# A change to a kernel

A Trainium2 kernel in Tile. Each change is traced through the code before it is run; then its result is given, and at the end why.

## The inputs

The reference program's inputs, by name, type and shape:

~~~text
x: float32 [625, 1024]
src: int32 [20000]
dst: int32 [20000]
edge_type_2: int32 [20000]
L0_gnn_ln_weight: float32 [1024]
L0_gnn_W_rel: float32 [2, 1024, 286]
L0_gnn_W_root: float32 [1024, 286]
L0_gnn_conv_bias: float32 [286]
L0_gnn_wo_weight: float32 [286, 1024]
L0_ffn_rW: float32 [1024, 8]
L0_ffn_rb: float32 [8]
L0_ffn_W1: float32 [8, 1024, 256]
L0_ffn_b1: float32 [8, 256]
L0_ffn_W2: float32 [8, 256, 1024]
L0_ffn_b2: float32 [8, 1024]
L0_ffn_sW1: float32 [2, 1024, 256]
L0_ffn_sb1: float32 [2, 256]
L0_ffn_sW2: float32 [2, 256, 1024]
L0_ffn_sb2: float32 [2, 1024]
~~~

## The kernel

This version passes the check below. Parts that the changes do not touch are left out, as marked.

~~~python
from contextlib import ExitStack
import concourse.bass as bass
import concourse.tile as tile
from concourse import mybir
from concourse._compat import with_exitstack
from concourse.masks import make_identity
F32 = mybir.dt.float32
F16 = mybir.dt.float16
BF16 = mybir.dt.bfloat16
I32 = mybir.dt.int32
I16 = mybir.dt.int16
AF = mybir.ActivationFunctionType
ALU = mybir.AluOpType
AX = mybir.AxisListType
N = 625
D = 1024
E = 20000
R = 2
F = 286
# ... lines 20 to 22 left out
TP = 125
NT = N // TP
KD = D // 128
EP = 125
EC = E // EP
# ... lines 28 to 32 left out
DEG = E // N
SLACK = 384
LOW = [max(0, (EP * c - SLACK) // DEG) for c in range(EC)]
SPAN = (EP - 1 + 2 * SLACK) // DEG + 2
GROUPS = (4,) * 4 + (8,) * 18
assert sum(GROUPS) == EC and LOW[-1] + SPAN >= N
QC = 32
NJ = 11
# ... lines 41 to 46 left out
NM = 5
FK = 96
NFK = 3
# ... lines 50 to 76 left out
):
    nc = tc.nc
    const = ctx.enter_context(tc.tile_pool(name="const", bufs=1))
    big = ctx.enter_context(tc.tile_pool(name="big", bufs=1))
# ... lines 81 to 84 left out
    def ps_acc(name):
        return psum.tile([128, 512], F32, tag="acc", name=name, bufs=5)
    def ps_mm(name):
        return psum.tile([128, 512], F32, tag="mm", name=name, bufs=3)
# ... lines 89 to 96 left out
    xh = big.tile([TP, NT, D], F32, name="xh")
# ... lines 98 to 114 left out
    gbig = gnn.enter_context(tc.tile_pool(name="gbig", bufs=1))
    oneh = gnn.enter_context(tc.tile_pool(name="oneh", bufs=5))
    grow = gnn.enter_context(tc.tile_pool(name="grow", bufs=2))
    wg = gbig.tile([128, KD, R + 1, F], F32, name="wg")
# ... lines 119 to 133 left out
    KEYS = R * N
    iota = const.tile([128, KEYS], F16, name="iota")
    nc.gpsimd.iota(iota, pattern=[[1, KEYS]], base=0, channel_multiplier=0,
                   allow_small_or_imprecise_dtypes=True)
    ident = const.tile([128, 128], F32, name="ident")
    make_identity(nc, ident)
    lower = const.tile([TP, NE, NE], F32, name="lower")
    nc.gpsimd.iota(lower, pattern=[[1, NE], [-1, NE]], base=0, channel_multiplier=0,
                   allow_small_or_imprecise_dtypes=True)
# ... lines 143 to 145 left out
    key = const.tile([EP, EC], F32, name="key")
    nc.vector.scalar_tensor_tensor(key, ety_i, float(N), dst_i, op0=ALU.mult, op1=ALU.add)
# ... lines 148 to 182 left out
    nT = big.tile([128, KD, N], F32, tag="actT", name="nT")
    def to_columns(t, row, colT, scaled):
        for g in range(2):
            p = ps_mm(f"p_t{g}_{t}")
            pv = p[:, : 4 * TP].rearrange("p (k n) -> p k n", k=4)
            for k in range(4):
                at = (4 * g + k) * 128
                nc.tensor.transpose(pv[:, k, :], row[:, at : at + 128], ident[:TP, :TP])
            o = colT[:, 4 * g : 4 * g + 4, t * TP : (t + 1) * TP]
            if scaled:
                w = vT[:, 4 * g : 4 * g + 4][:, :, None].to_broadcast([128, 4, TP])
                nc.vector.tensor_mul(o, pv, w)
            else:
                nc.scalar.copy(o, pv)
    CT = gbig.tile([128, NM, KEYS], F32, name="CT")
    PASSES = [(0, 418), (418, 418), (836, KEYS - 836)]
    def count_pass(i, between):
        c0, cn = PASSES[i]
        accs = [ps_acc(f"cnt_{i}_{m}") for m in range(NM)]
        for c in range(EC):
            oh_s = oneh.tile([EP, NM * 128], F16, tag="oh_s", name=f"ohs_{i}_{c}")
            nc.vector.tensor_scalar(oh_s, iota[:EP, : NM * 128], srcf[:, c : c + 1], None,
                                    op0=ALU.is_equal)
            oh_k = oneh.tile([EP, 418], F16, tag="oh_k", name=f"ohk_{i}_{c}")
# ... lines 207 to 221 left out
    def project():
        for m in range(NM):
            n = rows_of[m]
            for r in range(R):
                p = ps_mm(f"p_rel_{m}_{r}")
                for k in range(KD):
                    nc.tensor.matmul(p[:n, :F], nT[:, k, m * 128 : m * 128 + n], wg[:, k, r, :],
                                     start=(k == 0), stop=(k == KD - 1))
                nc.scalar.copy(P[:n, m, r, :F], p[:n, :F])
        for d in range(NT):
            p = ps_mm(f"p_root_{d}")
            for k in range(KD):
                nc.tensor.matmul(p[:TP, :F], nT[:, k, d * TP : (d + 1) * TP], wg[:, k, R, :],
                                 start=(k == 0), stop=(k == KD - 1))
            nc.vector.tensor_add(agg[:, d, :], p[:TP, :F], cb)
    def aggregate(d, r):
        p = ps_mm(f"p_agg_{d}_{r}")
        at = r * N + d * TP
# ... lines 240 to 260 left out
    def output_proj(d):
        p = ps_mm(f"p_elT_{d}")
        pv = p[:FK, : NFK * TP].rearrange("p (k n) -> p k n", k=NFK)
# ... lines 264 to 267 left out
        for s in range(2):
            cols = slice(s * 512, (s + 1) * 512)
            p = ps_acc(f"p_y_{d}_{s}")
            for k in range(NFK):
                n = FK if k < NFK - 1 else FL
                nc.tensor.matmul(p[:TP, :], eT[:n, k, :], wo_t[:n, k, cols],
                                 start=(k == 0), stop=(k == NFK - 1))
            nc.vector.tensor_add(xh[:, d, cols], xh[:, d, cols], p[:TP, :])
        h2 = rows.tile([TP, D], F32, tag="h", name=f"h2_{d}")
        layernorm(xh[:, d, :], h2, f"ln2_{d}")
        h2s[d] = h2
    def between0(c):
        t, at = divmod(c, EC // NT)
        if at == 8:
            norms(t)
        if at == 24:
            if t == 0:
                transpose_vec()
            to_columns(t, hns[t], nT, True)
    count_pass(0, between0)
    project()
# ... lines 289 to 294 left out
    def gate(d):
        p = ps_mm(f"p_gate_{d}")
# ... lines 297 to 300 left out
    for s in range(NT + 4):
# ... lines 302 to 306 left out
        if 0 <= s - 4 < NT:
            to_columns(s - 4, h2s[s - 4], h2T, False)
    gnn.close()
    hid = ctx.enter_context(tc.tile_pool(name="hid", bufs=2))
# ... lines 311 to 314 left out
    def route():
        full = [TP, NT, NE, NE]
        other = gates[:, :, None, :].to_broadcast(full)
        own = gates[:, :, :, None].to_broadcast(full)
        above = const.tile(full, F32, name="above")
        equal = const.tile(full, F32, name="equal")
        nc.vector.tensor_tensor(above, other, own, op=ALU.is_gt)
        nc.vector.tensor_tensor(equal, other, own, op=ALU.is_equal)
        nc.vector.tensor_mul(equal, equal, lower[:, None, :, :].to_broadcast(full))
# ... lines 324 to 330 left out
        wide = [TP, NT, NE]
        nc.vector.tensor_sub(ex, gates, top[:, :, None].to_broadcast(wide))
# ... lines 333 to 339 left out
        nc.vector.tensor_mul(w[:, :, NS:], ex, inv[:, :, None].to_broadcast(wide))
    def output_biases():
        for a, b in ((0, 3), (3, NT)):
            p = ps_mm(f"p_wT_{a}")
            for d in range(a, b):
                nc.tensor.transpose(p[: NS + NE, (d - a) * TP : (d - a + 1) * TP], w[:, d, :],
                                    ident[:TP, :TP])
            nc.vector.tensor_copy(wT[:, a * TP : b * TP], p[: NS + NE, : (b - a) * TP])
        for d in range(NT):
            for s in range(2):
                cols = slice(s * 512, (s + 1) * 512)
                p = ps_acc(f"p_b2_{d}_{s}")
                nc.tensor.matmul(p[:TP, :], wT[:, d * TP : (d + 1) * TP], b2x[:, cols],
                                 start=True, stop=True)
                nc.vector.tensor_add(xh[:, d, cols], xh[:, d, cols], p[:TP, :])
    hTs = {}
    CUTS = ((0, 313), (313, N))
    def expert_in(i):
        w1, _ = loaded[i]
        hT = hid.tile([128, HK, N], F32, tag="hT", name=f"hT_{i}")
        for t in range(HK):
            b = KD + i * HK + t
            for a, z in CUTS:
                p = ps_mm(f"p_h_{i}_{t}_{a}")
# ... lines 364 to 366 left out
                nc.scalar.activation(hT[:, t, a:z], p[:, : z - a], AF.Gelu, bias=vT[:, b : b + 1])
        hTs[i] = hT
    def expert_out(i, store):
        _, w2 = loaded[i]
        for d in range(NT):
            for s in range(2):
                cols = slice(s * 512, (s + 1) * 512)
                p = ps_acc(f"p_o_{i}_{d}_{s}")
                for k in range(HK):
                    nc.tensor.matmul(p[:TP, :], hTs[i][:, k, d * TP : (d + 1) * TP], w2[:, k, cols],
                                     start=(k == 0), stop=(k == HK - 1))
                nc.vector.scalar_tensor_tensor(xh[:, d, cols], p[:TP, :], w[:, d, i : i + 1],
                                               xh[:, d, cols], op0=ALU.mult, op1=ALU.add)
                if store:
                    nc.gpsimd.dma_start(out[d * TP : (d + 1) * TP, cols], xh[:, d, cols])
# ... lines 382 to 392 left out
def sparse_kernel(
    ctx: ExitStack,
    tc: tile.TileContext,
    flag,
    x: bass.AP,
    src: bass.AP,
    dst: bass.AP,
    edge_type: bass.AP,
    ln_w: bass.AP,
    W_rel: bass.AP,
    W_root: bass.AP,
# ... lines 404 to 416 left out
):
    nc = tc.nc
    def pool(stack, name, bufs=1, side="left", **kw):
        return stack.enter_context(tc.tile_pool(name=name, bufs=bufs, side=side,
# ... lines 421 to 423 left out
    banks_of = ExitStack()
    psum, nacc = [banks_of.enter_context(tc.tile_pool(name="psum", bufs=1, space=bass.MemoryType.PSUM))], [3]
    dram = ctx.enter_context(tc.tile_pool(name="dram", bufs=1, space=bass.MemoryType.DRAM))
    h2d = dram.tile([N, D], F32, name="h2d")
    x1d = dram.tile([N, D], F32, name="x1d")
    yt = dram.tile([2 * YB, D], F32, name="yt")
    def ps_acc(name):
        return psum[0].tile([128, 512], F32, tag="acc", name=name, bufs=nacc[0])
    def ps_mm(name):
        return psum[0].tile([128, 512], F32, tag="mm", name=name, bufs=3)
    def bcast_rows(v, parts):
        return bass.AP(tensor=v.tensor, offset=v.offset, ap=[[0, parts], [1, v.shape[0]]])
    gnn = ExitStack()
    gbig = pool(gnn, "gbig")
    gsum = pool(gnn, "gsum")
    rows = pool(gnn, "rows", NT)
    grow = pool(gnn, "grow", 2)
    cnts = ExitStack()
    cbig = pool(cnts, "cbig")
    crow = pool(cnts, "crow", 2)
    front = ExitStack()
    fbig = pool(front, "fbig", side="right")
    oneh = pool(front, "oneh", 8, side="right")
# ... lines 447 to 455 stand in the diff
    lnw = fbig.tile([KD, 128], F32, name="lnw")
    nc.scalar.dma_start(lnw, ln_w.rearrange("(k p) -> k p", p=128))
    xh = gsum.tile([128, NT, D], F32, name="xh")
    wg = fbig.tile([128, KD, R + 1, F], F32, name="wg")
# ... lines 460 to 469 stand in the diff
        nc.sync.dma_start(xh[r, NT - 1, :], x[(NT - 1) * TP + r.start : (NT - 1) * TP + r.stop, :])
    for r in range(R):
        load_w(r, W_rel[r])
    low = fbig.tile([EH, 2, 2], F32, name="low")
    nc.gpsimd.iota(low[:, 0], pattern=[[EP, 2]], base=-SLACK, channel_multiplier=2 * EP,
                   allow_small_or_imprecise_dtypes=True)
    ident = const.tile([128, 128], F32, name="ident")
    make_identity(nc, ident)
    iota = fbig.tile([128, 128], F16, name="iota")
    nc.gpsimd.iota(iota, pattern=[[1, 128]], base=0, channel_multiplier=0,
                   allow_small_or_imprecise_dtypes=True)
    KR = 2 * SPAN
    onec = const.tile([128, 1], F32, name="onec")
# ... lines 483 to 489 left out
    nc.gpsimd.iota(lower, pattern=[[1, NE], [-1, NE]], base=0, channel_multiplier=0,
                   allow_small_or_imprecise_dtypes=True)
    below = const.tile([TP, TP], F16, name="below")
    nc.gpsimd.iota(below, pattern=[[1, TP]], base=0, channel_multiplier=-1,
                   allow_small_or_imprecise_dtypes=True)
    it = const.tile([TP, 128], F16, name="it")
    nc.gpsimd.iota(it, pattern=[[1, 128]], base=0, channel_multiplier=0,
                   allow_small_or_imprecise_dtypes=True)
    tid = const.tile([TP, 2, NT], F16, name="tid")
    nc.gpsimd.iota(tid, pattern=[[YB, 2], [TP, NT]], base=1, channel_multiplier=1,
# ... lines 500 to 503 left out
    for half in range(2):
        for i, (step, base) in enumerate(((1, NQ), (2, half), (2, 0))):
            nc.gpsimd.iota(kt[:, i, half * NH2 : (half + 1) * NH2], pattern=[[step, NH2]], base=base,
                           channel_multiplier=0, allow_small_or_imprecise_dtypes=True)
    nc.gpsimd.iota(kt[:, 0, 2 * NH2 :], pattern=[[1, NQ]], base=0, channel_multiplier=0,
                   allow_small_or_imprecise_dtypes=True)
    kq = const.tile([1, 4], F32, name="kq")
    nc.gpsimd.iota(kq, pattern=[[1, 4]], base=0, channel_multiplier=0, allow_small_or_imprecise_dtypes=True)
    nc.vector.memset(onec, 1.0)
    epsc = {}
    for i, eps in enumerate((LN_EPS, T5_EPS)):
# ... lines 515 to 529 left out
    nc.gpsimd.tensor_add(join, ident[:, :QC], ident[:, QC : 2 * QC])
    for i in (2, 3):
        nc.gpsimd.tensor_add(join, join, ident[:, QC * i : QC * (i + 1)])
    bd = dram.tile([3, NS + NE, D], F32, name="bd")
    nc.gpsimd.dma_start(bd[:, :NS, :], bass.AP(tensor=sb2.tensor, offset=sb2.offset,
                                               ap=[[0, 3], [D, NS], [1, D]]))
    nc.gpsimd.dma_start(bd[:, NS:, :], bass.AP(tensor=b2.tensor, offset=b2.offset,
                                               ap=[[0, 3], [D, NE], [1, D]]))
    b23 = const.tile([3 * QC, D], BF16, name="b23")
    def bias_parts():
        b2x = io.tile([3 * QC, D], F32, tag="io", name="b2x")
# ... lines 541 to 543 left out
        b2h = rt.tile([3 * QC, D], BF16, name="b2h")
        for j in range(3):
            with tc.issue_after(named.ins):
                nc.vector.tensor_copy(b2h, b2x)
            nc.scalar.copy(b23[j * QC : (j + 1) * QC], b2h[j * QC : (j + 1) * QC])
# ... lines 549 to 553 left out
    wo_t = gbig.tile([128, 2, D], F32, name="wo_t")
    FL = F - 256
    nc.sync.dma_start(wo_t, wo[:256].rearrange("(t p) m -> p t m", p=128))
    wo_r = gbig.tile([2 * QC, 512], F32, name="wo_r")
    for s in range(2):
        nc.sync.dma_start(wo_r[s * QC : s * QC + FL], wo[256:, s * 512 : (s + 1) * 512])
    nc.vector.tensor_scalar(low[:, 1], low[:, 0], 1.0 / DEG, 0.5 / DEG - 0.5, op0=ALU.mult, op1=ALU.add)
    nc.vector.tensor_scalar(low[:, 1], low[:, 1], ROUND, -ROUND, op0=ALU.add, op1=ALU.add)
    nc.vector.tensor_scalar(low[:, 1], low[:, 1], 0.0, 2.0, op0=ALU.max, op1=ALU.mult)
    SP_, KW_, VV_ = range(3)
    cols = fbig.tile([EP, 3, EC, 2], F16, name="cols")
    def edge_columns():
        rowf = fbig.tile([EH, 2, 2 * EP], F32, name="rowf")
        two = [EH, 2, EP]
        nc.vector.tensor_tensor(rowf[:, 0].rearrange("c (j p) -> c j p", j=2),
                                rows_i["ety"].rearrange("c (j p) -> c j p", j=2),
# ... lines 570 to 595 stand in the diff
        p = ps_mm("p_deg")
        nc.tensor.matmul(p[:1, : R * NT], onec[:TP], deg, start=True, stop=True)
        nc.vector.tensor_reduce(flagf[:, 0:1], p[:1, : R * NT], axis=AX.X, op=ALU.add)
        nc.vector.tensor_scalar(flagf[:, 0:1], flagf[:, 0:1], float(E), None, op0=ALU.not_equal)
    def rsqrt(v, eps, name, n=1):
        c = small.tile([TP, 4, NT], F32, tag="rsq", name=name)
        c = [c[:, i, :n] for i in range(4)]
        with ExitStack() as order:
            if n == 2:
                order.enter_context(tc.issue_after(second[1].ins))
            nc.scalar.activation(c[3], v, AF.Sqrt, bias=epsc[eps])
        nc.vector.reciprocal(c[0], c[3])
        nc.vector.scalar_tensor_tensor(c[1], v, eps, c[0], op0=ALU.add, op1=ALU.mult)
        nc.vector.scalar_tensor_tensor(c[2], c[1], -0.5, c[0], op0=ALU.mult, op1=ALU.mult)
        r = small.tile([TP, NT], F32, tag="rsqo", name=name + "o")[:, :n]
        nc.vector.scalar_tensor_tensor(r, c[2], 1.5, c[0], op0=ALU.add, op1=ALU.mult)
        return r
    def layernorm(row, h, name):
        st = small.tile([TP, 2, 6], F32, tag="st", name=name + "s")
        for s in range(2):
            nc.vector.bn_stats(st[:, s, :], row[:, s * 512 : (s + 1) * 512])
# ... lines 617 to 619 left out
        nc.vector.tensor_scalar(h, row, mv[:, 0:1], rstd, op0=ALU.subtract, op1=ALU.mult)
    vT = const.tile([128, NV], F32, name="vT")
    lT = const.tile([128, KD], F32, name="lT")
    def transpose_lnw():
        p = ps_mm("p_lnw")
        nc.tensor.transpose(p[:, :KD], lnw, ident[:KD, :KD])
        nc.scalar.copy(lT, p[:, :KD])
    def transpose_vec():
        p = ps_mm("p_vec")
        nc.tensor.transpose(p[:, :NV], vec, ident[:NV, :NV])
        nc.vector.tensor_copy(vT, p[:, :NV])
    hs = {}
    mv = const.tile([TP, NT, 2], F32, name="mv1")
    rstd = const.tile([TP, NT], F32, name="rstd")
    sc2 = const.tile([TP, 2, NT], F32, name="sc2")
# ... lines 635 to 650 stand in the diff
        return last
    def scales(a, b):
        n = b - a
        var = mv[:, a:b, 1]
        nc.vector.tensor_copy(rstd[:, a:b], rsqrt(var, LN_EPS, f"ln1_{a}", n))
        ms = small.tile([TP, NT], F32, tag="ms", name=f"ms_{a}")
        nc.vector.tensor_mul(ms[:, :n], var, rstd[:, a:b])
        nc.vector.tensor_mul(ms[:, :n], ms[:, :n], rstd[:, a:b])
        r = rsqrt(ms[:, :n], T5_EPS, f"t5_{a}", n)
        nc.vector.tensor_mul(sc2[:, 0, a:b], r, rstd[:, a:b])
        nc.vector.tensor_mul(sc2[:, 1, a:b], sc2[:, 0, a:b], sixteenth[:, a:b])
    def add_h(t):
        nc.vector.scalar_tensor_tensor(xh[:TP, t, :], hs[t], rstd[:, t : t + 1], xh[:TP, t, :],
                                       op0=ALU.mult, op1=ALU.add)
    evicted, second = [], []
    nT = fbig.tile([128, KD, N], F32, name="nT")
    def to_columns(t, row, colT, scaled):
        for g in range(2):
            p = ps_mm(f"p_t{g}_{t}")
            pv = p[:, : 4 * TP].rearrange("p (k n) -> p k n", k=4)
            for k in range(4):
                at = (4 * g + k) * 128
                nc.tensor.transpose(pv[:, k, :], row[:, at : at + 128], ident[:TP, :TP])
            o = colT[:, 4 * g : 4 * g + 4, t * TP : (t + 1) * TP]
            if scaled and g:
                v = nc.vector.tensor_mul(o, pv, lT[:, 4:8][:, :, None].to_broadcast([128, 4, TP]))
            elif scaled:
                for k in range(4):
                    a = nc.scalar.activation(o[:, k, :], pv[:, k, :], AF.Copy, scale=lT[:, k : k + 1])
            else:
                nc.scalar.copy(o, pv)
        if scaled and t == 0:
            evicted.extend((a, v))
    CT = cbig.tile([TP, NT, R * N], BF16, name="CT")
    def count_out(d, n, acc):
        xi = crow.tile([TP, R * WD], I32, tag="xi", name=f"xi_{d}")[:, : R * n]
        nc.scalar.activation(xi, acc[:, : R * n], AF.Copy, scale=256.0)
        five = [TP, NT, R * n]
        ct = crow.tile([TP, NT, R * WD], I32, tag="ct", name=f"ct_{d}")[:, :, : R * n]
        nc.vector.tensor_tensor(ct, xi[:, None, :].to_broadcast(five),
                                mask[:, :, None].to_broadcast(five), op=ALU.bitwise_and)
        for r in range(R):
            nc.scalar.copy(CT[:, :, r * N + d : r * N + d + n], ct.rearrange("p t (d r) -> p t d r", r=R)[:, :, :, r])
    nil = fbig.tile([1, 512], BF16, name="nil")
# ... lines 695 to 724 stand in the diff
                for b, end in enumerate(ends):
                    base = ends[b - 1] if b else 0
                    f, t = max(a, base), min(z, end)
                    if f >= t:
                        continue
                    first = b == len(accs)
                    if first:
                        accs.append(psum[0].tile([128, 512], F32, tag="cnt", name=f"cnt_{b}", bufs=2))
                        nc.tensor.matmul(accs[b], nil[:, :128], nil, start=True, stop=False)
                    last = c == EC - 1 or R * LOW[c + 1] >= end
                    nc.tensor.matmul(accs[b][:, f - base : t - base], oh_s[:, i, :], oh_k[:, i, f - a : t - a],
                                     start=False, stop=last)
                    if last:
                        for d in range(DB * b, min(DB * (b + 1), NT)):
                            for h in range(0, TP, WD):
                                count_out(d * TP + h, min(WD, TP - h), accs[b][:TP, R * (d * TP + h) - base :])
                between(c)
            c0 += g
    P = cbig.tile([TP, NT, R, 3, F + 1], BF16, name="P")
# ... lines 744 to 747 left out
    def project(i):
        r, m = divmod(i, NT)
        r = (r - 1) % (R + 1)
        p = ps_acc(f"p_pr_{m}_{r}")
        for k in range(KD):
            nc.tensor.matmul(p[:TP, :F], nT[:, k, m * TP : (m + 1) * TP], wg[:, k, r, :],
                             start=(k == 0), stop=(k == KD - 1))
        if r < R:
            rest = crow.tile([TP, F], F32, tag="rest", name=f"rest_{m}_{r}")
            nc.scalar.activation(rest, p[:TP, :F], AF.Copy, scale=sc2[:, 1, m : m + 1])
            parts = [P[:, m, r, i, :F] for i in range(3)]
            for i in range(2):
                nc.scalar.copy(parts[i], rest)
                nc.vector.tensor_sub(parts[2] if i else rest, rest, parts[i])
        else:
            nc.vector.scalar_tensor_tensor(agg[:, m, :], p[:TP, :F], sc2[:, 0, m : m + 1], cb,
                                           op0=ALU.mult, op1=ALU.add)
    def aggregate(d, r):
        p = ps_mm(f"p_agg_{d}_{r}")
        at = r * N + d * TP
# ... lines 768 to 771 left out
        nc.scalar.copy(deg[:, R * d + r : R * d + r + 1], p[:TP, F : F + 1])
# ... lines 773 to 775 left out
        nc.vector.scalar_tensor_tensor(agg[:, d, :], p[:TP, :F], inv[:, 1:2], agg[:, d, :],
                                       op0=ALU.mult, op1=ALU.add)
    els = {}
    def elu(d):
# ... lines 780 to 787 left out
        nc.scalar.copy(el[:, 256 + QC : F + QC], el[:, 256:F])
        els[d] = el
    eTs = {}
    def elu_columns(d):
        p = ps_mm(f"p_elT_{d}")
        pv = p[:, : 3 * TP].rearrange("p (k n) -> p k n", k=3)
        eT = grow.tile([128, 3, TP], F32, tag="eT", name=f"eT_{d}", bufs=NT)
        for k in range(3):
            n = min(128, 256 + 2 * QC - k * 128)
            nc.tensor.transpose(pv[:n, k, :], els[d][:, k * 128 : k * 128 + n], ident[:TP, :TP])
        nc.scalar.copy(eT[:, :2], pv[:, :2])
        nc.scalar.copy(eT[: 2 * QC, 2], pv[: 2 * QC, 2])
        eTs[d] = eT
    h2s = {}
    def output_proj(d):
        eT = eTs[d]
        ps = [ps_acc(f"p_y_{d}_{s}") for s in range(2)]
        for s in range(2):
            for k in range(2):
                nc.tensor.matmul(ps[s][:TP, :], eT[:, k, :], wo_t[:, k, s * 512 : (s + 1) * 512],
                                 start=(k == 0), stop=False)
        for s in range(2):
            r = slice(s * QC, s * QC + FL)
            nc.tensor.matmul(ps[s][:TP, :], eT[r, 2, :], wo_r[r], start=False, stop=True)
        for s in range(2):
            at = slice(s * 512, (s + 1) * 512)
            nc.vector.tensor_add(xh[:TP, d, at], xh[:TP, d, at], ps[s][:TP, :])
        h2 = rows.tile([TP, D], F32, tag="h", name=f"h2_{d}")
        layernorm(xh[:TP, d, :], h2, f"ln2_{d}")
        h2s[d] = h2
        for g in PARTS:
            at = slice(d * TP + g.start, d * TP + g.stop)
            nc.gpsimd.dma_start(h2d[at, :], h2[g, :])
            nc.gpsimd.dma_start(x1d[at, :], xh[g, d, :])
    def warm(n):
# ... lines 823 to 840 stand in the diff
        for a in range(2):
            to = bass.AP(tensor=yt.tensor, offset=yt.offset + (a * YB + 1) * D, ap=[[D, 128], [128 * D, NT], [1, D]])
# ... lines 843 to 853 stand in the diff
        at(c, aggregate, d, 0)
    for i in range(2):
        at(EC - 1, project, 12 + i)
        at(EC - 1, aggregate, 2 + i, 0)
    at(EC - 1, project, 14)
    at(EC - 1, aggregate, NT - 1, 0)
    for d in range(NT - 1):
        at(EC - 1, aggregate, d, 1)
        at(EC - 1, elu, d)
        if d > 1:
            at(EC - 1, elu_columns, d - 2)
    def between(c):
        for f, args in after[c]:
# ... lines 867 to 872 stand in the diff
    psum[0] = ctx.enter_context(tc.tile_pool(name="psum2", bufs=1, space=bass.MemoryType.PSUM))
    nacc[0] = 5
    in_w = ExitStack()
    w1a = pool(in_w, "w1a", side="right").tile([128, NE, KD, H], F32, name="w1a")
    def load_w1(es):
        for e in es:
            nc.sync.dma_start(w1a[:, e], W1[e].rearrange("(k p) h -> p k h", p=128))
    load_w1(range(2))
    sh_in = ExitStack()
    for s in range(NT + 2):
        if s == 0:
            aggregate(NT - 1, 1)
            elu(NT - 1)
            elu_columns(NT - 3)
            check()
            cnts.close()
# ... lines 889 to 899 left out
        if 0 <= s - 2 < NT:
            to_columns(s - 2, h2s[s - 2], h2T, False)
    gnn.close()
    hid = pool(ctx, "hid")
    io = pool(ctx, "io", 3)
    w2a = pool(ctx, "w2a").tile([128, NE, HK, D], F32, name="w2a")
# ... lines 906 to 910 left out
    def gate():
        p = ps_mm("p_gate")
        last = NT - 1
        for at in range(2):
            for k in range(KD // (3 * at + 1)):
                for i in range(4):
                    c, t = (2 * i + k, last) if at else (k, i)
# ... lines 918 to 922 left out
        p = ps_mm("p_gr")
        nc.tensor.transpose(p[:TP, :128], gT[:, 0, :], ident)
        nc.tensor.matmul(p[:TP, 128 : 128 + QC], gT[:, 1, :], join, start=True, stop=True)
        pv = p[:TP, : NT * QC].rearrange("p (t e) -> p t e", t=NT)
        nc.vector.tensor_copy(gates, pv[:, :, :NE])
    w = const.tile([TP, NT, NS + NE], F32, name="w")
    wT = hid.tile([3 * QC, N], BF16, name="wT")
    sel = const.tile([TP, NT, NE], F16, name="sel")
    wide = [TP, NT, NE]
    def route():
        full = [TP, NT, NE, NE]
        other = gates[:, :, None, :].to_broadcast(full)
        own = gates[:, :, :, None].to_broadcast(full)
# ... lines 936 to 938 left out
        nc.vector.tensor_tensor(above, other, own, op=ALU.is_gt)
        nc.vector.tensor_tensor(equal, other, own, op=ALU.is_equal)
        nc.vector.tensor_mul(equal, equal, lower[:, None, :, :].to_broadcast(full))
        nc.vector.tensor_add(above, above, equal)
        cnt = const.tile(wide, F32, name="cnt")
# ... lines 944 to 947 left out
        ex = const.tile(wide, F32, name="ex")
        nc.vector.tensor_sub(ex, gates, top[:, :, None].to_broadcast(wide))
# ... lines 950 to 956 left out
        nc.vector.tensor_mul(w[:, :, NS:], ex, inv[:, :, None].to_broadcast(wide))
    shT = hid.tile([128, NS, HK, N], F32, name="shT")
    def shared_in(i, t):
        b = KD + i * HK + t
        for a, z in CUTS:
            p = ps_acc(f"p_sh_{i}_{t}_{a}")
# ... lines 963 to 965 left out
            nc.scalar.activation(shT[:, i, t, a:z], p[:, : z - a], AF.Gelu, bias=vT[:, b : b + 1])
    wab = const.tile([TP, 2, NT], F32, name="wab")
    tok = const.tile([128, NJ], I32, name="tok")
    row = const.tile([128, NJ], I32, name="row")
    ej = const.tile([1, nt + 4], I32, name="ej")
    def slots():
        nc.vector.tensor_scalar(below, below, 0.0, None, op0=ALU.is_gt)
        ones = const.tile([TP, TP], F16, name="ones")
        nc.vector.memset(ones, 1.0)
        p = ps_mm("p_rank")
# ... lines 976 to 979 left out
        for t in range(NT - 1):
            nc.tensor.matmul(rank[:, t + 1 :, :], ones,
                             sel[:, t][:, None, :].to_broadcast([TP, NT - 1 - t, NE]),
                             start=False, stop=(t == NT - 2))
        q = ps_mm("p_load")
        for t in range(NT):
            nc.tensor.matmul(q[:TP, :NE], ones, sel[:, t], start=(t == 0), stop=(t == NT - 1))
        ti = const.tile([TP, 4, NE], I32, name="ti")
        nc.vector.tensor_scalar(ti[:, 3], q[:TP, :NE], float(QS - 1), None, op0=ALU.add)
        nc.vector.tensor_scalar(ti[:, 0], ti[:, 3], 7, None, op0=ALU.arith_shift_right)
        nc.vector.tensor_scalar(ti[:, 1], ti[:, 3], 6, 1, op0=ALU.arith_shift_right, op1=ALU.bitwise_and)
        nc.vector.tensor_scalar(ti[:, 2], ti[:, 3], 5, 1, op0=ALU.arith_shift_right, op1=ALU.bitwise_and)
        sc = const.tile([TP, 4, 3, 2 * NE], F32, name="sc")
        nc.vector.memset(sc, 0.0)
        nc.vector.tensor_copy(sc[:, 0, :, NE:], ti[:, :3])
        for i, s in enumerate((1, 2, 4)):
# ... lines 996 to 1004 left out
        nc.vector.tensor_scalar(taken[:, 1:2], taken[:, 0:1], -128.0, float(NJ * 128), op0=ALU.mult, op1=ALU.add)
        own = const.tile([TP, 5, NE], F32, name="own")
        nc.vector.tensor_scalar(own[:, 0], whole, 128.0, None, op0=ALU.mult)
        nc.vector.scalar_tensor_tensor(own[:, 1], half, float(HS), own[:, 0], op0=ALU.mult, op1=ALU.add)
        nc.vector.scalar_tensor_tensor(own[:, 2], base_q, float(QS), own[:, 1], op0=ALU.mult, op1=ALU.subtract)
        nc.vector.tensor_scalar(own[:, 2], own[:, 2], float(NH2 * 128), None, op0=ALU.add)
        nc.vector.scalar_tensor_tensor(own[:, 3], base_h, float(HS), own[:, 0], op0=ALU.mult, op1=ALU.subtract)
        nc.vector.tensor_scalar(own[:, 4], base_w, 128.0, float(NM2 * 128), op0=ALU.mult, op1=ALU.add)
        nc.vector.tensor_sub(own[:, 4], own[:, 4], own[:, 3])
        nc.vector.tensor_sub(own[:, 3], own[:, 3], own[:, 2])
        pos = const.tile(wide, F32, name="pos")
        nc.vector.tensor_tensor(pos, rank, own[:, 2][:, None, :].to_broadcast(wide), op=ALU.add)
        for i in range(2):
            inside = const.tile(wide, F32, name=f"inside_{i}")
            nc.vector.tensor_tensor(inside, rank, own[:, 1 - i][:, None, :].to_broadcast(wide), op=ALU.is_lt)
            nc.vector.tensor_mul(inside, inside, own[:, 3 + i][:, None, :].to_broadcast(wide))
            nc.vector.tensor_add(pos, pos, inside)
        gone = const.tile(wide, F32, name="gone")
        nc.vector.scalar_tensor_tensor(gone, pos, float(NJ * 128), taken[:, 1:2, None].to_broadcast(wide),
                                       op0=ALU.is_ge, op1=ALU.mult)
        nc.vector.tensor_sub(pos, pos, gone)
        m = const.tile([TP, 2, NT, NE], F32, name="m")
        nc.vector.scalar_tensor_tensor(m[:, 0], pos, -4096.0, sel, op0=ALU.add, op1=ALU.mult)
# ... lines 1028 to 1032 left out
        nc.vector.tensor_tensor(m, m, ab[:, :, :, None].to_broadcast(both_), op=ALU.is_equal)
        nc.vector.tensor_mul(m, m, w[:, None, :, NS:].to_broadcast(both_))
# ... lines 1035 to 1072 left out
        for at in (0, NH2):
# ... lines 1074 to 1093 left out
    def weights_T():
        nc.vector.tensor_scalar(w[:, :, NS:], w[:, :, NS:], float(NS), None, op0=ALU.mult)
# ... lines 1096 to 1106 left out
        for a, b in ((0, 3), (3, NT)):
            p = ps_mm(f"p_wT_{a}")
            for d in range(a, b):
                nc.tensor.transpose(p[: 3 * QC, (d - a) * TP : (d - a + 1) * TP], part[:, d, :],
                                    ident[:TP, :TP])
# ... lines 1112 to 1119 left out
    sh_in.close()
    mid = pool(ctx, "mid")
    hjT = mid.tile([128, NJ, HK, 128], F32, name="hjT")
    xts = ExitStack()
    xt = pool(xts, "xt", 2, side="right")
    _, e_of = nc.values_load_multi_w_load_instructions(
        ej, engines=[mybir.EngineType.PE, mybir.EngineType.Activation], min_val=0, max_val=NE - 1,
# ... lines 1127 to 1134 left out
    def fetch(j):
        xs = io.tile([128, D], F32, tag="io", name=f"xs_{j}")
# ... lines 1137 to 1140 left out
        for g in range(2):
            p = ps_acc(f"p_x{g}_{j}")
            for k in range(4):
                at = (4 * g + k) * 128
                nc.tensor.transpose(p[:, k * 128 : (k + 1) * 128], xs[:, at : at + 128], ident)
            o = t_[:, 4 * g : 4 * g + 4, :]
            pv = p.rearrange("p (k n) -> p k n", k=4)
            if g:
                nc.vector.tensor_copy(o, pv)
            else:
                copied = nc.scalar.copy(o, pv)
        xsT[j] = t_
        for jj, a, e in copies.get(j, ()):
            w1m[jj, a] = xt.tile([128, 1, KD, H], F32, tag="w1m", bufs=3, name=f"w1m_{jj}_{a}")
            with tc.issue_after(copied.ins):
                for k in range(0, KD, 2):
                    nc.scalar.copy(w1m[jj, a][:, :, k : k + 2], w1a[:, bass.ds(e, 1), k : k + 2])
    def expert_in(j):
        p = ps_mm(f"p_h_{j}")
# ... lines 1160 to 1168 left out
    def expert_mid(j):
        p = ps_mm(f"p_hT_{j}")
        for t in range(HK):
            nc.tensor.transpose(p[:, t * 128 : (t + 1) * 128], p_hs[j][:, t * 128 : (t + 1) * 128], ident)
        for t in range(HK):
            for a, b, e in parts(j):
                nc.scalar.activation(hjT[:, j, t, a:b], p[:, t * 128 + a : t * 128 + b], AF.Gelu,
                                     bias=bT[:, bass.ds(e, 1), t])
# ... lines 1177 to 1188 left out
    xts.close()
    in_w.close()
    late = pool(ctx, "late", side="right")
    sw2 = late.tile([128, NS, HK, D], F32, name="sw2")
    for i in range(NS):
        nc.sync.dma_start(sw2[:, i], sW2[i].rearrange("(k p) d -> p k d", p=128))
    x1 = late.tile([TP, NT, D], F32, name="x1")
# ... lines 1196 to 1200 left out
    for j in ORDER:
        for a, _, e in parts(j)[1:]:
            for k in range(HK):
                w2m[j, a, k] = gat.tile([128, D], F32, tag="y", name=f"w2m_{j}_{a}_{k}")
                nc.scalar.copy(w2m[j, a, k][:, None, :], w2a[:, bass.ds(e, 1), k, :])
    sent = []
    for n, j in enumerate(ORDER):
        y = gat.tile([128, D], F32, tag="y", name=f"ys_{j}")
        for s in range(2):
            at = slice(s * 512, (s + 1) * 512)
            p = ps_acc(f"p_yj_{j}_{s}")
            for k in range(HK):
                for a, b, e in parts(j):
                    made = nc.tensor.matmul(p[a:b], hjT[:, j, k, a:b],
# ... lines 1215 to 1218 left out
            else:
                nc.scalar.copy(y[:, at], p)
        sent.append(nc.gpsimd.indirect_dma_start(
            out=yt, out_offset=bass.IndirectOffsetOnAxis(ap=row[:, j : j + 1], axis=0), in_=y, in_offset=None,
            bounds_check=2 * YB - 1, oob_is_err=False))
        for s in sent[:-1]:
            tc.declare_no_dep(sent[-1].ins, s.ins, reason="rows of different slots")
    gs = {}
    for d in range(NT):
        for a in range(2):
            at = a * YB + 1 + d * TP
            gs[d, a] = gat.tile([128, D], F32, tag="y", name=f"g_{d}_{a}")
# ... lines 1231 to 1233 left out
    def add(*args):
        with ExitStack() as order:
            if added:
                order.enter_context(tc.issue_after(added[-1].ins))
            added.append(nc.vector.scalar_tensor_tensor(*args, op0=ALU.mult, op1=ALU.add))
# ... lines 1239 to 1241 left out
    def store(d, at):
        for g, eng in zip(PARTS, (nc.sync, nc.scalar)):
            eng.dma_start(out[d * TP + g.start : d * TP + g.stop, at], x1[g, d, at])
    banks = 0
    for d in range(NT):
# ... lines 1247 to 1249 left out
        own = slice(d * TP, (d + 1) * TP)
        for at in ((0, 512), (512, D)) if d < NT - 1 else ((0, 512), (512, 768), (768, D)):
            n = at[1] - at[0]
            at = slice(*at)
            p = (ps_mm if banks % 8 > 4 else ps_acc)(f"p_o_{d}_{at.start}")
            banks += 1
            with tc.issue_after(made.ins):
                for i in range(NS):
                    for k in range(HK):
                        nc.tensor.matmul(p[:TP, :n], shT[:, i, k, own], sw2[:, i, k, at],
                                         start=(i == 0 and k == 0), stop=False)
                nc.tensor.matmul(p[:TP, :n], wT[:, own], b23[:, at], start=False, stop=True)
            add(x1[:, d, at], p[:TP, :n], 1.0 / NS, x1[:, d, at])
            if d == NT - 1:
                store(d, at)
        if d < LATE:
            add_experts(d)
        if d < NT - 1:
            store(d, slice(0, D))
def gnn_ffn_kernel(tc, *args):
    nc = tc.nc
    with tc.tile_pool(name="flags", bufs=1) as flags:
        flag = flags.tile([1, 1], I32, name="flag")
        sparse_kernel(tc, flag, *args)
        off = nc.values_load(flag, min_val=0, max_val=EC * 4 + 1)
        with tc.If(off > 0):
            dense_kernel(tc, *args)
_INS = [
    "x", "src", "dst", "edge_type_2", "L0_gnn_ln_weight", "L0_gnn_W_rel", "L0_gnn_W_root",
    "L0_gnn_conv_bias", "L0_gnn_wo_weight", "L0_ffn_rW", "L0_ffn_rb", "L0_ffn_W1", "L0_ffn_b1",
    "L0_ffn_W2", "L0_ffn_b2", "L0_ffn_sW1", "L0_ffn_sb1", "L0_ffn_sW2", "L0_ffn_sb2",
]
_OUTS = [((N, D), "float32")]
def kernel(**inputs):
    import numpy as _np
    import concourse.bacc as _bacc
    import concourse.tile as _tile
    from concourse import mybir as _mybir
    from concourse.bass_utils import run_bass_kernel_spmd as _run
    nc = _bacc.Bacc("TRN2", target_bir_lowering=False, num_devices=1)
    arrays, args = {}, []
    for name in _INS:
        a = _np.ascontiguousarray(inputs[name])
        arrays[f"in_{name}_dram"] = a
        args.append(nc.dram_tensor(f"in_{name}_dram", a.shape, _mybir.dt.from_np(a.dtype), kind="ExternalInput").ap())
    for i, (shape, dtype) in enumerate(_OUTS):
        dt = _mybir.dt.from_np(_np.dtype(dtype))
        args.append(nc.dram_tensor(f"out_{i}_dram", shape, dt, kind="ExternalOutput").ap())
# ... lines 1298 to 1301 left out
~~~

## The check

Each version is built for the chip and then run in the instruction-level simulator with its race detector on. The run must end, and the outputs must be finite and agree with the reference within bounds. A version can fail by a data race, a semaphore race, a deadlock, NaN or inf, wrong values, a read of memory that it has not written, or a refusal by the build. The simulator fills memory that was never written with NaN and refuses most reads of bytes that still belong to an earlier tile. Tile gives a tile its slot at its first write; tiles of one tag take their slots in the order in which the code first writes them, while other ready work may be reordered; a deadlock over slots is found when the kernel is built.

## Change 1, to the kernel above

~~~diff
--- before.py
+++ after.py
@@ -447,9 +447,9 @@
     PARTS = (slice(0, 112), slice(112, TP))
     EH = EC // 2
     rows_i = {}
-    for name, v, eng in (("ety", edge_type, nc.sync), ("dst", dst, nc.scalar), ("src", src, nc.sync)):
+    for name, v in (("ety", edge_type), ("dst", dst), ("src", src)):
         ti = fbig.tile([EH, 2 * EP], I32, name=f"{name}_i")
-        eng.dma_start(ti, v.rearrange("(c p) -> c p", p=2 * EP))
+        nc.scalar.dma_start(ti, v.rearrange("(c p) -> c p", p=2 * EP))
         rows_i[name] = ti
     NV = KD + (NS + NE) * HK
     vec = fbig.tile([NV, 128], F32, name="vec")
@@ -460,10 +460,13 @@
     def load_x(t, n):
         nc.sync.dma_start(xh[:, t : t + n, :], bass.AP(tensor=x.tensor, offset=x.offset + t * TP * D,
                                                        ap=[[D, 128], [TP * D, n], [1, D]]))
-    def load_w(r, w):
-        nc.sync.dma_start(wg[:, :, r, :], w.rearrange("(k p) f -> p k f", p=128))
-    load_x(0, 1)
-    load_w(R, W_root)
+    def load_w(r, w, *ks):
+        for k in ks or (slice(0, KD),):
+            nc.sync.dma_start(wg[:, k, r, :], w.rearrange("(k p) f -> p k f", p=128)[:, k])
+    HALVES = [slice(s * 512, (s + 1) * 512) for s in range(2)]
+    for s in HALVES:
+        nc.sync.dma_start(xh[:, 0, s], x[:128, s])
+    load_w(R, W_root, slice(0, KD // 2), slice(KD // 2, KD))
     load_x(1, 1)
     load_x(2, 2)
     for r in PARTS:
@@ -570,26 +573,25 @@
                                 low[:, 1][:, :, None].to_broadcast(two), op=ALU.subtract)
         nc.vector.scalar_tensor_tensor(rowf[:, 1], rows_i["dst"], float(R), rowf[:, 0],
                                        op0=ALU.mult, op1=ALU.add)
-        nc.vector.tensor_copy(rowf[:, 0], rows_i["src"])
-        p = ps_mm("p_edge")
-        pv = p[:EP, : 2 * EC].rearrange("p (a j c) -> p a j c", a=2, j=2)
+        got = nc.vector.tensor_copy(rowf[:, 0], rows_i["src"])
+        ps = [ps_acc("p_edge"), ps_mm("p_edge_k")]
         for a in (0, 1):
             for j in range(2):
-                nc.tensor.transpose(pv[:, a, j, :], rowf[:, a, j * EP : (j + 1) * EP], ident[:EH, :EH])
-        wide = [EP, EH, 2, 2]
-        def column(v):
-            return v.rearrange("p (c j) b -> p c j b", j=2)
-        def pairs(v):
-            return v.rearrange("p j c -> p c j")[:, :, :, None].to_broadcast(wide)
+                nc.tensor.transpose(ps[a][:EP, j:EC:2], rowf[:, a, j * EP : (j + 1) * EP], ident[:EH, :EH])
         with tc.issue_after(table.ins):
-            nc.scalar.copy(column(cols[:, KW_]), pairs(pv[:, 1]))
-        q = fbig.tile([EP, 3, 2, EH], F32, name="q")
-        nc.vector.tensor_scalar(q[:, 0], pv[:, 0], -float(TP // 2), 1.0 / TP, op0=ALU.add, op1=ALU.mult)
+            nc.scalar.copy(cols[:, KW_], pairs(ps[1][:EP, :EC]))
+        return got, ps[0][:EP, :EC]
+    def pairs(v):
+        return v[:, :, None].to_broadcast([EP, EC, 2])
+    def source_columns(v, behind):
+        q = fbig.tile([EP, 2, EC], F32, name="q")
+        with tc.issue_after(behind.ins):
+            nc.vector.tensor_scalar(q[:, 0], v, -float(TP // 2), 1.0 / TP, op0=ALU.add, op1=ALU.mult)
         nc.vector.tensor_scalar(q[:, 1], q[:, 0], ROUND, -ROUND, op0=ALU.add, op1=ALU.add)
-        nc.vector.scalar_tensor_tensor(q[:, 2], q[:, 1], -float(TP), pv[:, 0], op0=ALU.mult, op1=ALU.add)
-        nc.scalar.copy(column(cols[:, SP_]), pairs(q[:, 2]))
-        return nc.vector.tensor_scalar(column(cols[:, VV_].bitcast(I16)), pairs(q[:, 1]), 4096.0, 7168.0,
+        nc.vector.scalar_tensor_tensor(cols[:, SP_], pairs(q[:, 1]), -float(TP), pairs(v),
                                        op0=ALU.mult, op1=ALU.add)
+        nc.vector.tensor_scalar(cols[:, VV_].bitcast(I16), pairs(q[:, 1]), 4096.0, 7168.0,
+                                op0=ALU.mult, op1=ALU.add)
     flagf = const.tile([1, 2], F32, name="flagf")
     deg = const.tile([TP, R * NT], F32, name="deg")
     def check():
@@ -635,16 +637,20 @@
     def stats(t):
         st = small.tile([TP, 2, 6], F32, tag="st", name=f"st_{t}")
         for s in range(2):
-            with tc.issue_after((second[0] if t > 1 else evicted[1] if t else behind).ins):
+            with tc.issue_after((second[0] if t > 1 else first if t else behind).ins):
                 nc.vector.bn_stats(st[:, s, :], xh[:TP, t, s * 512 : (s + 1) * 512])
         nc.vector.bn_aggr(mv[:, t, :], st.rearrange("p a b -> p (a b)"))
         neg = small.tile([TP, 1], F32, tag="neg", name=f"neg_{t}")
         last = nc.vector.tensor_scalar(neg, mv[:, t, 0:1], -1.0, None, op0=ALU.mult)
         h = rows.tile([TP, D], F32, tag="h", name=f"h_{t}")
+        own, rest = (HALVES[0], HALVES[1]) if t < 2 else (slice(0, D), None)
         with ExitStack() as order:
             if t == 1:
                 order.enter_context(tc.issue_after(evicted[0].ins))
-            moved = nc.scalar.activation(h, xh[:TP, t, :], AF.Identity, bias=neg)
+            moved = nc.scalar.activation(h[:, own], xh[:TP, t, own], AF.Identity, bias=neg)
+        if rest:
+            with tc.issue_after(last.ins):
+                last = nc.vector.tensor_scalar(h[:, rest], xh[:TP, t, rest], neg, None, op0=ALU.add)
         if t == 1:
             second.extend((last, moved))
         hs[t] = h
@@ -695,30 +701,32 @@
     nc.vector.memset(nil, 0.0)
     MAXG = max(GROUPS)
     ends = [R * TP * min(DB * (b + 1), NT) for b in range((NT + DB - 1) // DB)]
+    made = {}
+    def one_hots(c0, g):
+        oh_s = oneh.tile([EP, MAXG, 128], F16, tag="oh_s", name=f"ohs_{c0}")
+        oh_k = oneh.tile([EP, MAXG, KR], F16, tag="oh_k", name=f"ohk_{c0}")
+        def both(what, n):
+            return [EP, g, n // 2, 2], cols[:, what, c0 : c0 + g][:, :, None, :].to_broadcast([EP, g, n // 2, 2])
+        def halves(v):
+            return v.rearrange("p g (a b) -> p g a b", b=2)
+        row = iota[:EP].rearrange("p (a b) -> p a b", b=2)
+        shape, key = both(SP_, 128)
+        os = halves(oh_s[:, :g, :])
+        with ExitStack() as order:
+            if c0 < 8:
+                order.enter_context(tc.issue_after((second[0] if c0 else evicted[1]).ins))
+            nc.vector.tensor_tensor(os, row[:, None].to_broadcast(shape), key, op=ALU.is_equal)
+        last = nc.vector.tensor_tensor(os, os, both(VV_, 128)[1], op=ALU.mult)
+        shape, key = both(KW_, KR)
+        with tc.issue_after(last.ins):
+            nc.vector.tensor_tensor(halves(oh_k[:, :g, :]), row[:, None, :SPAN].to_broadcast(shape), key,
+                                    op=ALU.is_equal)
+        return oh_s, oh_k, last
     def count_windows(between):
         accs = []
         c0 = 0
         for g in GROUPS:
-            oh_s = oneh.tile([EP, MAXG, 128], F16, tag="oh_s", name=f"ohs_{c0}")
-            oh_k = oneh.tile([EP, MAXG, KR], F16, tag="oh_k", name=f"ohk_{c0}")
-            def both(what, n):
-                return [EP, g, n // 2, 2], cols[:, what, c0 : c0 + g][:, :, None, :].to_broadcast([EP, g, n // 2, 2])
-            def halves(v):
-                return v.rearrange("p g (a b) -> p g a b", b=2)
-            order = ExitStack()
-            if c0 == 0:
-                order.enter_context(tc.issue_after(ahead.ins))
-            elif c0 == 8:
-                order.enter_context(tc.issue_after(second[0].ins))
-            row = iota[:EP].rearrange("p (a b) -> p a b", b=2)
-            shape, key = both(SP_, 128)
-            os = halves(oh_s[:, :g, :])
-            nc.vector.tensor_tensor(os, row[:, None].to_broadcast(shape), key, op=ALU.is_equal)
-            nc.vector.tensor_tensor(os, os, both(VV_, 128)[1], op=ALU.mult)
-            shape, key = both(KW_, KR)
-            nc.vector.tensor_tensor(halves(oh_k[:, :g, :]), row[:, None, :SPAN].to_broadcast(shape), key,
-                                    op=ALU.is_equal)
-            order.close()
+            oh_s, oh_k = made.pop(c0) if c0 in made else one_hots(c0, g)[:2]
             for i in range(g):
                 c = c0 + i
                 a, z = R * LOW[c], R * min(LOW[c] + SPAN, N)
@@ -823,18 +831,19 @@
         for _ in range(n):
             nc.tensor.matmul(scrap[:, :128], iota, iota, start=True, stop=True)
     scrap = ps_acc("scrap")
-    warm(24)
-    behind = edge_columns()
+    warm(18)
+    behind, sources = edge_columns()
     transpose_lnw()
-    warm(40)
-    ahead = stats(0)
+    warm(14)
+    source_columns(sources, stats(0))
+    to_columns(0, hs[0], nT, True)
     after = {c: [] for c in range(EC)}
     def at(c, f, *args):
         after[c].append((f, args))
-    for t, (c0, c1) in enumerate(((0, 3), (4, 9), (13, 19), (16, 22), (20, 26))):
+    for t, (c0, c1) in enumerate(((0, 3), (6, 11), (9, 14), (13, 18))):
         if t:
-            at(c0, stats, t)
-        at(c1, to_columns, t, None, nT, True)
+            at(c0, stats, t + 1)
+        at(c1, to_columns, t + 1, None, nT, True)
     zero = fbig.tile([128, D], F32, name="zero")
     def clear():
         nc.gpsimd.memset(zero, 0.0)
@@ -843,11 +852,10 @@
             nc.sync.dma_start(to, zero[:, None, :].to_broadcast([128, NT, D]))
     at(50, clear)
     at(30, transpose_vec)
-    at(6, scales, 0, 2)
-    at(18, scales, 2, 4)
-    at(21, scales, 4, NT)
-    for i, c in enumerate((7, 15, 21, 24, 28, 46, 64, 82, 100, 118, 134, 148)):
-        at(c, project, i)
+    at(10, scales, 2, 4)
+    at(14, scales, 4, NT)
+    for i, c in enumerate((3, 12, 15, 20, 38, 56, 74, 92, 110, 128, 146)):
+        at(c, project, i + 1)
     for t in range(NT):
         at(40 + 16 * t, add_h, t)
     for d, c in enumerate((126, 141)):
@@ -867,6 +875,11 @@
             if f is to_columns:
                 args = (args[0], hs[args[0]], *args[2:])
             f(*args)
+    oh_s, oh_k, first = one_hots(0, GROUPS[0])
+    made[0] = oh_s, oh_k
+    stats(1)
+    scales(0, 2)
+    project(0)
     count_windows(between)
     front.close()
     banks_of.close()
~~~

### Trace

1. The diff in order.
 a. The three edge-list loads all go on `nc.scalar`; tiles `ety_i`, `dst_i`, `src_i` keep their shapes.
 b. `load_w` takes k slices; `xh[:, 0]` and `wg[:, :, R]` each arrive in two DMAs; new name `HALVES`.
 c. `edge_columns` uses an "acc" bank and an "mm" bank instead of one "mm" bank; the source arithmetic moves to `source_columns`; `q` shrinks.
 d. `stats` splits `h` for t < 2 between ScalarE and VectorE and names a new predecessor `first`.
 e. `one_hots` is lifted out of `count_windows`; new dict `made`; new order edges.
 f. The start sequence and the `at(...)` schedule move; `to_columns(0)`, `one_hots(0)`, `stats(1)`, `scales(0, 2)` and `project(0)` now precede `count_windows`.

2. Loads. `xh[:, 0, s]` from `x[:128, s]` with s = 0:512 and 512:1024 covers 128 x 1024, the same rows as `load_x(0, 1)`. For `W_root`, k = 0:4 and 4:8, and both sides are [128, 4, 286]; KD = 8, so nothing is missed. The other callers, `load_w(r, W_rel[r])`, pass no ks and get `slice(0, KD)`. Nothing before a reader is left unwritten. Moving two edge loads to another HWDGE queue leaves each reader on its own completion wait, which Tile generates.

3. Shape of the edge transposes. E = 20000 and EP = 125 give EC = 160 and EH = 80. `rowf[:, a, j * EP : (j + 1) * EP]` is [80, 125]; its transpose is [125, 80]; `ps[a][:EP, j:EC:2]` selects j, j+2, ..., 158+j, which is 80 columns. Row c of `rowf` holds edges 250c to 250c+249, so half j is chunk 2c+j, exactly column 2c+j. First trip: c = 0, j = 0 lands in column 0; middle: c = 40, j = 1 in column 81; last: c = 79, j = 1 in column 159. The old form reached the same order through `column`.
 Is a stepped PSUM output legal for a transpose? The Trainium skill's PSUM page limits 1- and 2-byte transposes, which write pairs into one word; `rowf` and the output are F32, so every element fills its own word. The second transpose into a bank may clear the written-bits of the first, but that page says bits are cleared and data stay, and nothing accumulates here. Values hold.

4. Readers of those banks. `ps[0]` is source (`rowf[:, 0]` after `got`), `ps[1]` the key. `cols[:, KW_]` is [125, 160, 2] and `pairs(ps[1][:EP, :EC])` broadcasts to the same shape. In `source_columns`, `cols[:, SP_]` takes `pairs(q[:, 1])` from SBUF and `pairs(v)` from PSUM.
 Does this give VectorE two PSUM inputs? The PSUM page allows one; `q` is in `fbig`, so only `v` is PSUM. Numbers: v = 124 gives 62/125 = 0.496, rounds to 0, SP = 124; v = 125 gives 0.504, rounds to 1, SP = 0; v = 624 gives 4.496, rounds to 4, SP = 124. VV for 4 is 4*4096 + 7168 = 23552, inside int16. Formulae equal the removed ones. `rowf[:, 0]` is overwritten by `got` after the op that makes `rowf[:, 1]` reads it; that is a tracked WAR on VectorE.

5. PSUM slots. "acc" has 3 and "mm" 3, plus "cnt" 2: eight banks.
 "acc" first writes: scrap (0), p_edge (1), p_pr_0_2 (2), then p_pr_1_2 wants scrap's slot. Does scrap outlive that? The printed `warm` calls end with `warm(14)`, before `source_columns`; scrap is then free. p_edge is last read by the SP operation, which needs the edge transposes and `q`, whose first operation is ordered behind `stats(0)`; none of these needs a later acc tile.
 "mm": p_edge_k (0), p_lnw (1), p_t0_0 (2), p_t1_0 reuses slot 0. p_edge_k is released by the KW copy, ordered after `table`; `table` is made in left-out lines that precede this use, as in the old code. No later bank is needed for that release. No slot cycle.

6. `stats`. Call order: in `source_columns(sources, stats(0))` the argument runs first. For t = 0, `behind` is already bound at the outer level to `got`, a VectorE instruction. `h[:, own]` (columns 0:512) comes from ScalarE as x + neg, `h[:, rest]` (512:1024) from `tensor_scalar(..., neg, None, op0=ALU.add)`, also x - mean. `neg` is a [125, 1] F32 scalar just written by VectorE. The VectorE page warns that such a read is stale without a semaphore; this is ordinary Tile code, and Tile tracks the RAW on `neg` and emits the wait. The two halves together cover all 1024 columns before `to_columns` transposes read them. For t = 2..4, own = 0:1024 and rest is None.

7. New order names, first read against binding.
 `evicted` is extended in `to_columns` at t = 0, now called before `one_hots(0)`: a from g = 0 (ScalarE), v from g = 1 (VectorE), so `evicted[1]` exists.
 `first` is the outer result of `one_hots(0)`, bound before `stats(1)`. Does `first = b == len(accs)` clobber it? That one is local to `count_windows`. It is a VectorE multiply, matching the `bn_stats` it orders.
 `second` is filled by `stats(1)`, before `scales(0, 2)` reads `second[1]` and before `one_hots(4)` reads `second[0]`. GROUPS give c0 = 0, 4, 8, 12, 16, 24, ...; only 0 and 4 satisfy `c0 < 8`.
 `made` is later rebound to a matmul, `made = nc.tensor.matmul(...)`. Would `made.pop(c0)` meet that? `count_windows` has finished tracing by then. `made[0]` is popped at c0 = 0; later groups miss the dict and build their own.
 Every edge points at an instruction traced earlier, so the edges with the data dependencies form no cycle.

8. One-hot slots. "oneh" has 8 slots per tag. c0 = 0 is written first, then 4 onward in code order; only the c0 = 0 pair is held early, and its readers are the first four chunks. The matmuls need "cnt" banks and `nil`, neither waiting on a ninth one-hot.

9. The schedule, by hand. `to_columns(0)` before the loop; `to_columns(1)` at c = 3, added before `project(1)` at 3. `stats` 2, 3, 4 at 6, 9, 13; `scales(2, 4)` at 10 follows 2 and 3; `scales(4, 5)` at 14 follows 13. `to_columns` 2, 3, 4 at 11, 14, 18.
 Projects 1 to 11 fall at 3, 12, 15, 20, 38, 56, 74, 92, 110, 128, 146. For i = 0..4, r = (0-1) % 3 = 2 = R and m = i: `project(2)` at 12 has nT from 11 and `sc2` from 10; `project(3)` at 15 follows 14; `project(4)` at 20 follows 18 and 14. i = 5..9 are relation 0, done at 110, before `aggregate(0, 0)` at 126. i = 10, 11 are relation 1, and 12 to 14 stay at EC-1, so all fifteen occur once.
 `project(0)` before the windows reads nT columns 0:125, `wg[:, :, 2]`, `sc2[:, 0, 0:1]` and `cb`; the first three are written by step 7's sequence. The write of `cb` is in left-out lines and is not judged.
 `add_h(0)` at 40 changes `xh` after `stats(0)` read it; `add_h(4)` at 104 follows `scales(4, 5)`.

10. Names removed. `ahead` and `column` have no printed readers left. `h` tiles number five in `rows` with NT = 5 slots, as needed. `q` falls from six rows of 80 to two of 160 F32, so `fbig` shrinks.

11. Weighing. No suspicion survived. The riskiest new access is the early `project(0)` with the early `to_columns(0)`, whose operands must already be traced; the calls `transpose_lnw()`, `stats(0)`, `stats(1)` and `scales(0, 2)` ahead of it close that. Next is the split `h`, closed by the two halves covering 0:1024. What remains uncertain lies in left-out lines. The forecast is that this version passes.

Verdict before the run: it passes the check (chance of passing: 86 in 100).

### Result

The version passed the check. It also gave the right result on a Trainium2 chip.

## Why change 1 passed

A near version read memory that it had not written, or went out of bounds:

~~~text
RuntimeError: Attempt to read data for sbuf tensor sc2_204 (id: 43) accessed memory that's uninitialized
~~~

From that version to this one (the hunks that bear on the fault; 3 others are left out):

~~~diff
--- before.py
+++ after.py
@@ -840,5 +842,6 @@
         after[c].append((f, args))
     for t, (c0, c1) in enumerate(((0, 3), (6, 11), (9, 14), (13, 18))):
-        at(c0, stats, t + 1)
+        if t:
+            at(c0, stats, t + 1)
         at(c1, to_columns, t + 1, None, nT, True)
     zero = fbig.tile([128, D], F32, name="zero")
@@ -850,8 +853,7 @@
     at(50, clear)
     at(30, transpose_vec)
-    at(2, scales, 0, 2)
     at(10, scales, 2, 4)
     at(14, scales, 4, NT)
-    for i, c in enumerate((4, 12, 15, 20, 38, 56, 74, 92, 110, 128, 146)):
+    for i, c in enumerate((3, 12, 15, 20, 38, 56, 74, 92, 110, 128, 146)):
         at(c, project, i + 1)
     for t in range(NT):
@@ -874,4 +876,8 @@
                 args = (args[0], hs[args[0]], *args[2:])
             f(*args)
+    oh_s, oh_k, first = one_hots(0, GROUPS[0])
+    made[0] = oh_s, oh_k
+    stats(1)
+    scales(0, 2)
     project(0)
     count_windows(between)
~~~

The easiest place to break was `project(0)`, which now stands before `count_windows(between)`. There `divmod(0, 5)` gives r = 0, which `(r - 1) % (R + 1)` turns into 2 = R, so the else branch runs and reads `sc2[:, 0, m : m + 1]` with m = 0. Only `scales` is printed as writing `sc2`.

The near version also called `project(0)` before the windows, but left `at(2, scales, 0, 2)` in the schedule. That call runs only inside `between(2)`, later in the code. `scales(0, 2)` also needs `mv[:, 0:2]`, and `stats(1)` was likewise scheduled, by the unguarded `at(c0, stats, t + 1)` at c = 0. Tile cannot order a read behind a write that the code issues later, so the read met unwritten bytes. The message names the tensor, `sc2_204`, and "uninitialized"; it names no instruction, so `project(0)` as the reader is likely, by code order.

Here `stats(1)` and `scales(0, 2)` precede `project(0)`, and `if t:` drops the second `stats(1)`. The deciding rule, that a read must follow its write in code order, comes from the code and the message.

The later projects hold too: `project(2)` at 12 follows `scales(2, 4)` at 10, and `project(4)` at 20 follows `scales(4, NT)` at 14.

The trace in hindsight. Step 9 decided it, with step 11: `project(0)` reads `sc2[:, 0, 0:1]`, written by the earlier `scales(0, 2)`. The near run failed on that tensor.

Step 10 is false in "`h` tiles number five in `rows`": `tag="h"` is also used by `h2_{d}` in `output_proj`, so ten tiles share the five slots. The second five reuse slots whose last printed reader is `add_h`, at 40 to 104. Step 9 is false in one attribution: `wg[:, :, 2]` is written by the two `load_w(R, W_root, ...)` transfers of step 2, not by step 7's sequence; they too precede `project(0)`, so its conclusion holds.

Step 5 leaned on the left-out `table`, as did step 7's claim that every edge points backwards; step 9 left `cb` open. The pass settles these for the build and simulator, and the chip run gave the right result.

To carry over. When a call is hoisted out of a scheduled loop, list each tensor it reads and check that the writer, and the writer's own inputs, are hoisted ahead of it too.
